# Adaptive-LayerNorm block with causal linear attention and a gated feed-forward layer

A Trainium2 kernel in raw Bass, and a series of changes to it. Each change is traced through the code, then its result is given.

The kernel normalises and modulates `x`, runs causal linear attention in chunks of 128 rows, adds the gated projection to `x`, and then runs a gated feed-forward layer on the result. Each engine has its own program, and only semaphores order the engines: a prologue prepares weights, modulation columns and the first two blocks, then `step` handles two chunks per block, then `fstep` handles feed-forward blocks. The operands of the QKV, score and output products are split into a float32r high part and a float32r remainder, and PE sums three products in PSUM. ACT evaluates activations and most high parts, DVE does subtractions, masks and sums, Pool does the inverse deviations, residual sums and some weight work, and SP issues most loads and stores. SBUF is reused by address: `stage_m2` and `wg` lie over `stage_w`, and `qpad_h` and `qpad_l` lie over the two halves of `stage_m`.

## The inputs

The reference program's inputs, by name, type and shape:

~~~text
L0_attn_x: float32 [1, 8192, 512]
L0_attn_w_qkv: float32 [1536, 512]
L0_attn_b_qkv: float32 [1536]
L0_attn_w_out: float32 [512, 512]
L0_attn_b_out: float32 [512]
L0_ffn_w_gate: int32 [1536, 512]
L0_ffn_w_up: int32 [1536, 512]
L0_ffn_w_down: int32 [512, 1536]
L0_c: float32 [1, 512]
L0_wmod: float32 [512, 3072]
~~~

## The kernel

This version passes the check below. Parts that the changes do not touch are left out, as marked.

~~~python
from contextlib import ExitStack
import concourse.bass as bass
from concourse import mybir
F32 = mybir.dt.float32
F32R = mybir.dt.float32r
I32 = mybir.dt.int32
ALU = mybir.AluOpType
ACT = mybir.ActivationFunctionType
P = 128
HD = 32
HG = P // HD
HV = HD + 1
LN_EPS = 1e-5
ATTN_EPS = 1e-6
W_SCALE = 1.0 / 127.0
W_HELD = 100.0
AX = mybir.AxisListType.X
def adaln_block(nc, x, wqkv_t, b_qk, b_v, wout_t, b_out, w_ffn, c_in, wmod_t, out):
    T, C = x.shape
    F = w_ffn.shape[0] // 3 // C
    wg_t, wu_t = (w_ffn[i * C * F:(i + 1) * C * F].rearrange("(k p n) -> p k n", p=P, n=F) for i in (0, 1))
    wd_t = w_ffn[2 * C * F:3 * C * F].rearrange("(k p n) -> p k n", p=P, n=C)
    KC = C // P
    KF = F // P
    H = C // HD
    GV = HG * HV
    CH = P
    TB = 2 * CH
    NB = T // TB
    NT = 4
    FB = NT * P
    NF = T // FB
    assert NB % 2 == 0 and NB >= 6 and NF % 2 == 0 and KC == 4 and KF % 2 == 0
    MID = 1
    SCORE_ORDER = (2, 3, 0, 1)
    TURN_AT = KF - 4
    turn_bank = (6, 7, 4, 5)
    NP = 3 * C * F // (NB * P)
# ... lines 39 to 41 left out
    x1_dram = nc.dram_tensor("x1_dram", (T, C), F32, kind="Internal").ap()
    x1_chunks = x1_dram.rearrange("(n p) c -> n p c", p=P)
    x1_blocks = x1_dram.rearrange("(n t p) c -> n p t c", p=P, t=NT)
    gates_dram = nc.dram_tensor("gates_dram", (2, C), F32, kind="Internal").ap()
    out_blocks = out.rearrange("(n t p) c -> n p t c", p=P, t=NT)
    with ExitStack() as ctx:
        def sem(name):
            return ctx.enter_context(nc.semaphore(name))
        base = (nc.sbuf_base + 63) // 64 * 64
        top = [base]
        def at(name, shape, dtype, offset):
            return nc.alloc_sbuf_tensor_at(name, shape, dtype, offset=offset)
# ... lines 54 to 60 left out
        ident = sb("ident", (P, P), F32)
        mod_cols = sb("mod_cols", (P, 4 * KC), F32)
        gb_rows = sb("gb_rows", (P, C), F32)
        neg_half = sb("neg_half", (P, NT), F32)
# ... lines 65 to 70 left out
        wqkv_at = top[0]
        wqkv_h = sb("wqkv_h", (P, KC, 3 * C), F32R)
        wqkv_l = sb("wqkv_l", (P, KC, 3 * C), F32R)
        wu = at("wu", (P, KC, F), F32R, wqkv_at)
        wd = at("wd", (P, KF, C), F32R, wqkv_at + KC * F * 4)
        wout_h = sb("wout_h", (P, KC, C), F32R)
        wout_l = sb("wout_l", (P, KC, C), F32R)
        wu_full = at("wu_full", (P, KC, F), F32, wqkv_at)
        wd_full = at("wd_full", (P, KF, C), F32, wqkv_at + KC * F * 4)
        stage_at = top[0]
        stage_w = sb("stage_w", (P, KC, 3 * C), F32)
        stage_m = sb("stage_m", (P, 2, KC, C), F32)
        stage_m2 = at("stage_m2", (P, 3, KC, C), F32, stage_at)
        wg = at("wg", (P, KC, F), F32R, stage_at)
        wg_full = at("wg_full", (P, KC, F), F32, stage_at)
        qpad_h = at("qpad_h", (P, KC, HG, CH), F32R, stage_at + KC * F * 4)
        qpad_l = at("qpad_l", (P, KC, HG, CH), F32R, stage_at + (KC * F + KC * HG * CH) * 4)
        assert KC * F == KC * 3 * C and HG * CH == C
        phase1_at = top[0]
# ... lines 90 to 119 left out
        gab_rows = sb("gab_rows", (P, C), F32)
        gates = sb("gates", (P, 4, KC), F32)
        ones_row = sb("ones_row", (P, P), F32)
        piece_at = top[0]
# ... lines 124 to 147 left out
        y = sb("y", (P, NT, C), F32)
        assert top[0] <= nc.sbuf_usable_end
        bank = [ctx.enter_context(nc.psum_tensor(f"bank{b}", (P, 512), F32)) for b in range(8)]
        state_bank = bank[4:6]
        ring = bank[6:8]
        consts_ready = sem("consts_ready")
        c_loaded = sem("c_loaded")
        bias_cols_loaded = sem("bias_cols_loaded")
        bias_rows_loaded = sem("bias_rows_loaded")
        silu_ready = sem("silu_ready")
        wmod_loaded = [sem(f"wmod_loaded{s}") for s in range(6)]
        cols_ready = sem("cols_ready")
        wqkv_loaded = [sem(f"wqkv_loaded{k}") for k in range(KC)]
        wqkv_h_ready = sem("wqkv_h_ready")
        wqkv_ready = sem("wqkv_ready")
        wqkv_mid_ready = sem("wqkv_mid_ready")
        wmod_scaled = sem("wmod_scaled")
        wmod_summed = sem("wmod_summed")
        neg_ready = sem("neg_ready")
        gab_ready = sem("gab_ready")
        gates_ready = sem("gates_ready")
        gates_stored = sem("gates_stored")
        gates_loaded = sem("gates_loaded")
        wout_loaded = sem("wout_loaded")
        wout_scaled = sem("wout_scaled")
        wout_h_ready = sem("wout_h_ready")
        wout_ready = sem("wout_ready")
        state_zeroed = sem("state_zeroed")
        setup_step = sem("setup_step")
# ... lines 177 to 185 left out
        x_turned = sem("x_turned")
        hf_ready = sem("hf_ready")
        hh_ready = sem("hh_ready")
        hl_ready = sem("hl_ready")
        qk_done = sem("qk_done")
        qk_read = sem("qk_read")
        elu_parts = sem("elu_parts")
        qk_ready = sem("qk_ready")
        k_turned = sem("k_turned")
        k_rows_ready = sem("k_rows_ready")
        v_done = sem("v_done")
        v_ready = sem("v_ready")
        pads_cleared = sem("pads_cleared")
        pad_h_ready = sem("pad_h_ready")
        pad_l_ready = sem("pad_l_ready")
        scores_done = sem("scores_done")
        masked_ready = sem("masked_ready")
        context_done = sem("context_done")
        den_ready = sem("den_ready")
        rden_ready = sem("rden_ready")
        ctx_ready = sem("ctx_ready")
        state_done = sem("state_done")
        state_ready = sem("state_ready")
        ctx_turned = sem("ctx_turned")
        ctx_h_ready = sem("ctx_h_ready")
# ... lines 211 to 252 left out
        def phase2_blocks(eng, step):
            step(0, 0, 0, True, True)
            with eng.Fori(0, (NF - 2) // 2) as j:
                step(2 * j + 1, j, 1, False, True)
                step(2 * j + 2, j + 1, 0, False, True)
            step(NF - 1, (NF - 2) // 2, 1, False, False)
        @block.sync
        def _(sp):
            def load_wmod(s, place, order):
                rows = wmod_t[s * C:(s + 1) * C].rearrange(order, p=P)
                sp.dma_start(place, rows).then_inc(wmod_loaded[s], 16)
            BY_TILE, BY_ROW = "(k p) c -> p k c", "(p k) c -> p k c"
            sp.dma_start(products[:], c_in.partition_broadcast(P)).then_inc(c_loaded, 16)
            sp.dma_start(xb[:, 0], x_blocks[0]).then_inc(x_loaded[0], 16)
            for s in range(2):
                load_wmod(s, stage_m[:, s], BY_TILE)
            for k in range(KC):
                sp.dma_start(stage_w[:, k], wqkv_t[k * P:(k + 1) * P]).then_inc(wqkv_loaded[k], 16)
                if k == 1:
                    sp.dma_start(bqk_cols[:], b_qk).then_inc(bias_cols_loaded, 16)
            sp.dma_start(xb[:, 1], x_blocks[1]).then_inc(x_loaded[1], 16)
            sp.wait_ge(cols_ready, 1)
            load_wmod(2, stage_m[:, 0], BY_ROW)
            sp.dma_start(bv_rows[:], b_v.partition_broadcast(P)).then_inc(bias_rows_loaded, 16)
            sp.dma_start(gab_rows[:], b_out.partition_broadcast(P)).then_inc(bias_rows_loaded, 16)
            sp.wait_ge(wqkv_ready, KC - 1)
            sp.wait_ge(wqkv_mid_ready, 1)
            sp.dma_start(stage_m2[:, 2], wout_t.rearrange("(k p) n -> p k n", p=P)).then_inc(wout_loaded, 16)
            for s in (3, 4):
                load_wmod(s, stage_m2[:, s - 3], BY_TILE)
            def spread_gate(i, rows):
                sp.wait_ge(gates_ready, i + 1)
                sp.dma_start(gates_dram[i].rearrange("(p k) -> p k", p=P), gates[:, i]).then_inc(gates_stored, 16)
                sp.wait_ge(gates_stored, 16 * (i + 1))
                sp.dma_start(rows, gates_dram[i].partition_broadcast(P)).then_inc(gates_loaded, 16)
            spread_gate(0, ga_rows)
            sp.wait_ge(wout_ready, 1)
            load_wmod(5, stage_m2[:, 2], BY_ROW)
            def store_x1(chunk, c):
                sp.wait_ge(x1_ready, chunk + 1)
                sp.dma_start(x1_chunks[chunk], xres[:, c]).then_inc(x1_stored[c], 16)
            def step(i, half, parity, first, has_x, has_proj):
                if not first:
                    sp.wait_ge(piece_read, 2 * i)
                sp.dma_start(piece[:], w_pieces[i]).then_inc(piece_loaded, 16)
                if has_x:
                    sp.wait_ge(xn_ready, 2 * i + 2)
                    sp.dma_start(xb[:, parity], x_blocks[i + 2]).then_inc(x_loaded[parity], 16)
                if has_proj and not has_x:
                    sp.wait_ge(xn_ready, 2 * NB)
                    sp.dma_start(x1b[0][:], x1_blocks[0]).then_inc(x1_loaded[0], 16)
                for c in range(2):
                    if not first:
                        sp.wait_ge(x1_stored[c], 16 * i)
                    sp.dma_start(xres[:, c], x_chunks[2 * i + c]).then_inc(xres_loaded[c], 16)
                    if c == 1:
                        store_x1(2 * i, 0)
                    elif not first:
                        store_x1(2 * i - 1, 1)
                if first:
                    spread_gate(1, gb_rows[:])
# ... lines 314 to 318 left out
            def fstep(b, half, parity, first, has_next):
                sp.wait_ge(y_ready, NT * b + NT)
                sp.dma_start(out_blocks[b], y[:]).then_inc(y_stored, 16)
            def fstep_load(b, parity):
                sp.dma_start(x1b[parity][:], x1_blocks[b + 2]).then_inc(x1_loaded[parity], 16)
# ... lines 324 to 336 left out
        def _(pool):
# ... lines 338 to 349 left out
            def rstd_of(m):
                pool.wait_ge(stats_ready, 2 * m + 2)
                pool.tensor_tensor(var_eps[:, 0:2], mean_var[:, 0:2, 1], eps_cols[:, 0:2], ALU.add).then_inc(var_ready, 1)
                pool.wait_ge(var_ready, m + 1)
                pool.tensor_tensor(rstd[:, 0:2], var_eps[:, 0:2], neg_half[:, 0:2], ALU.pow).then_inc(rstd_ready, 1)
            def f_rstd_of(b):
                pool.wait_ge(f_stats, NT * b + NT)
                pool.tensor_tensor(var_eps[:], mean_var[:, :, 1], eps_cols[:], ALU.add).then_inc(f_var, 1)
                pool.wait_ge(f_var, b + 1)
                pool.tensor_tensor(rstd[:], var_eps[:], neg_half[:], ALU.pow).then_inc(f_rstd, 1)
            def residual(chunk, loads, c):
                pool.wait_ge(xres_loaded[c], 16 * loads)
                if isinstance(chunk, int) and chunk == 0:
                    pool.wait_ge(gab_ready, 1)
                pool.tensor_tensor(xres[:, c], xres[:, c], gab_rows[:], ALU.add).then_inc(xres_ready, 1)
            def scale_wmod(s):
                pool.wait_ge(wmod_loaded[s], 16)
                pool.tensor_tensor(stage_m2[:, s - 3], stage_m2[:, s - 3],
                                   silu_rows[:].unsqueeze(1).broadcast_to((P, KC, C)), ALU.mult).then_inc(wmod_scaled, 1)
            rstd_of(0)
            pool.wait_ge(wqkv_h_ready, MID + 1)
            pool.tensor_tensor(wqkv_l[:, MID], stage_w[:, MID], wqkv_h[:, MID].bitcast(F32), ALU.subtract)\
                .then_inc(wqkv_mid_ready, 1)
            rstd_of(1)
            pool.wait_ge(silu_ready, 1)
            scale_wmod(3)
            scale_wmod(4)
            def step(i, half, parity, first, has_x, has_proj):
                if not has_proj:
                    pool.wait_ge(v_done, 2 * NB)
                    pool.dma_start(wu[:], wu_t).then_inc(wu_loaded, 16)
                    pool.dma_start(wd[:], wd_t).then_inc(wd_loaded, 16)
                if first:
                    scale_wmod(5)
                residual(2 * i, i + 1, 0)
                if has_x:
                    rstd_of(i + 2)
                elif has_proj:
                    f_rstd_of(0)
                residual(2 * i + 1, i + 1, 1)
                if first:
                    pool.wait_ge(wmod_summed, 3 * KC)
                    pool.dma_start(wg[:], wg_t).then_inc(wg_loaded, 16)
            phase1_blocks(pool, step)
# ... lines 394 to 404 left out
        def _(act):
            act.wait_ge(c_loaded, 16)
            act.activation(silu_rows[:], products[:], ACT.Silu).then_inc(silu_ready, 1)
            def turn_in(m, banks=ring):
                for u in range(2):
                    act.wait_ge(x_turned, 2 * m + u + 1)
                    if u == 0:
                        act.wait_ge(hl_ready, 2 * m)
                    for q in range(2):
                        k = 2 * u + q
                        act.activation(hf[:, k], banks[u][:, q * TB:(q + 1) * TB], ACT.Identity,
                                       bias=mod_cols[:, k:k + 1],
                                       scale=mod_cols[:, KC + k:KC + k + 1]).then_inc(hf_ready, 1)
            def turn_in_first():
                for u in range(2):
                    act.wait_ge(x_turned, u + 1)
                    for q in range(2):
                        k = 2 * u + q
                        act.activation(hf[:, k], ring[u][:, q * TB:(q + 1) * TB], ACT.Identity,
                                       bias=mod_cols[:, k:k + 1],
                                       scale=mod_cols[:, KC + k:KC + k + 1]).then_inc(hf_ready, 1)
            def elu(n, g, b):
                act.wait_ge(qk_done, 4 * n + g + 1)
                if g >= 2:
                    act.wait_ge(qk_ready, 4 * n + g - 1)
                for s in range(2):
                    act.activation(e_part[:, g % 2, s], ring[b][:, s * TB:(s + 1) * TB], ACT.Relu,
                                   bias=neg_bqk_cols[:, s * KC + g:s * KC + g + 1], scale=-1.0)
                for s in range(2):
                    last = act.activation(r_part[:, g % 2, s], ring[b][:, s * TB:(s + 1) * TB], ACT.Relu,
                                          bias=bqk_cols[:, s * KC + g:s * KC + g + 1])
                last.then_inc(qk_read, 1)
                act.wait_ge(qk_read, 4 * n + g + 1)
                act.activation(e_part[:, g % 2], e_part[:, g % 2], ACT.Exp, scale=-1.0).then_inc(elu_parts, 1)
            def k_in(n, u, from_bank, parity):
                act.wait_ge(k_turned, 2 * n + u + 1)
                act.activation(k_rows[:, parity, :, 2 * u:2 * u + 2, :],
                               from_bank[:, :].rearrange("p (g c d) -> p c g d", g=2, c=2), ACT.Copy)\
                   .then_inc(k_rows_ready, 1)
            def spread_high(chunk, parity, c):
                for j in range(HG):
                    rows = slice(HD * j, HD * (j + 1))
                    act.activation(qpad_h[rows, :, j], qk[rows, parity, :, 0, c * CH:(c + 1) * CH], ACT.Copy)
                act.activation(k_h[:], qk[:, parity, :, 1, c * CH:(c + 1) * CH], ACT.Copy).then_inc(pad_h_ready, 1)
            def ctx_split(chunk, c, from_bank):
                act.wait_ge(ctx_turned, chunk + 1)
                act.activation(ctx_h[:, c], from_bank[:, :].rearrange("p (k t) -> p k t", k=KC), ACT.Copy)\
                   .then_inc(ctx_h_ready, 1)
            def wqkv_high(k):
                act.wait_ge(wqkv_loaded[k], 16)
                act.activation(wqkv_h[:, k], stage_w[:, k], ACT.Copy).then_inc(wqkv_h_ready, 1)
            wqkv_high(0)
            act.wait_ge(cols_ready, 1)
            turn_in_first()
            for k in range(1, KC):
                wqkv_high(k)
            act.wait_ge(bias_cols_loaded, 16)
            act.wait_ge(neg_ready, 1)
            for g in range(3):
                elu(0, g, g % 2)
            k_in(0, 0, bank[0], 0)
            elu(0, 3, 1)
            turn_in(1, bank[2:4])
            act.wait_ge(pads_cleared, 1)
            act.wait_ge(qk_ready, 4)
            spread_high(0, 0, 0)
            k_in(0, 1, bank[1], 0)
            act.wait_ge(wout_scaled, 1)
            act.activation(wout_h[:], stage_m2[:, 2], ACT.Copy).then_inc(wout_h_ready, 1)
            def sum_wmod():
                for s, cols in ((3, mod_cols[:, 2 * KC:3 * KC]), (4, mod_cols[:, 3 * KC:4 * KC]), (5, gates[:, 1])):
                    act.wait_ge(wmod_scaled, s - 2)
                    for k in range(KC):
                        act.activation(stage_m2[:, s - 3, k], stage_m2[:, s - 3, k], ACT.Copy,
                                       accum_out=cols[:, k:k + 1]).then_inc(wmod_summed, 1)
            def step(i, half, parity, first, has_x, has_proj):
                if not first:
                    ctx_split(2 * i - 1, 1, ring[0])
                if has_proj:
                    elu(i + 1, 0, 1)
                act.wait_ge(scores_done, 8 * i + 4)
                spread_high(2 * i + 1, parity, 1)
                if has_proj:
                    elu(i + 1, 1, 0)
                    elu(i + 1, 2, 1)
                    elu(i + 1, 3, 0)
                    k_in(i + 1, 0, ring[0], 1 - parity)
                if first:
                    sum_wmod()
                if has_proj:
                    act.wait_ge(scores_done, 8 * i + 8)
                    act.wait_ge(qk_ready, 4 * i + 8)
                    spread_high(2 * i + 2, 1 - parity, 0)
                if not has_proj:
                    for k in range(KC - 1):
                        turn_in_block0(k)
                ctx_split(2 * i, 0, ring[1])
                if not has_proj:
                    turn_in_block0(KC - 1)
                if has_proj:
                    k_in(i + 1, 1, ring[0], 1 - parity)
                if has_x:
                    turn_in(i + 2)
            def turn_in_block0(k):
                act.wait_ge(f_turned, k + 1)
                if k == 0:
                    act.wait_ge(piece_read, 2 * NB)
                else:
                    act.wait_ge(f_l, k)
                act.activation(gf_first[:], ring[0][:], ACT.Identity, bias=mod_cols[:, 2 * KC + k:2 * KC + k + 1],
                               scale=mod_cols[:, 3 * KC + k:3 * KC + k + 1]).then_inc(f_mod, 1)
            phase1_blocks(act, step)
            def f_turn_in(b, pair):
                for k in (2 * pair, 2 * pair + 1):
                    act.wait_ge(f_turned, KC * b + k + 1)
                    act.wait_ge(f_l, KC * b + k - 1)
                    act.activation(gf[:, k % 2], bank[turn_bank[k]][:], ACT.Identity,
                                   bias=mod_cols[:, 2 * KC + k:2 * KC + k + 1],
                                   scale=mod_cols[:, 3 * KC + k:3 * KC + k + 1]).then_inc(f_mod, 1)
            def silu(b, k):
                act.wait_ge(gu_done, KF * b + k + 1)
                if not (isinstance(b, int) and b == 0 and k < 2):
                    act.wait_ge(hid_ready, KF * b + k - 1)
                act.activation(sil[:, k % 2], bank[4 + 2 * (k % 2)][:], ACT.Silu, scale=W_SCALE)\
                   .then_inc(sil_ready, 1)
            def hid_split(b, k):
                act.wait_ge(hid_ready, KF * b + k + 1)
                if not (isinstance(b, int) and b == 0 and k < 4):
                    act.wait_ge(down_k, KF * b + k - 3)
                act.activation(hid_h[:, k % 4], hid[:, k % 2], ACT.Copy).then_inc(hid_h_ready, 1)
            def fstep(b, half, parity, first, has_next):
                silu(b, 0)
                if first:
                    ctx_split(2 * NB - 1, 1, bank[2])
                for k in range(KF):
                    if k == TURN_AT and has_next:
# ... lines 541 to 547 left out
        def _(dve):
            def normalise(m, loads, parity):
                dve.wait_ge(x_loaded[parity], 16 * loads)
                for t in range(2):
                    dve.bn_stats(bn[:, t], xb[:, parity, t]).then_inc(bn_done, 1)
                dve.wait_ge(bn_done, 2 * m + 2)
                dve.memset(wait_pad[:], 0.0)
                for t in range(2):
                    dve.bn_aggr(mean_var[:, t], bn[:, t]).then_inc(stats_ready, 1)
            def normalise2(m, parity):
                dve.wait_ge(rstd_ready, m + 1)
                if not (isinstance(m, int) and m == 0):
                    dve.wait_ge(x_turned, 2 * m)
                for t in range(2):
                    dve.tensor_scalar(xn[:, t], xb[:, parity, t], mean_var[:, t, 0:1], rstd[:, t:t + 1],
                                      ALU.subtract, ALU.mult).then_inc(xn_ready, 1)
            def split_h(m):
                if not (isinstance(m, int) and m == 0):
                    dve.wait_ge(v_done, 2 * m)
                for u in range(2):
                    k = slice(2 * u, 2 * u + 2)
                    dve.wait_ge(hf_ready, 4 * m + 2 * u + 2)
                    dve.tensor_copy(hh[:, k], hf[:, k]).then_inc(hh_ready, 1)
                    dve.wait_ge(hh_ready, 2 * m + u + 1)
                    dve.tensor_tensor(hl[:, k], hf[:, k], hh[:, k].bitcast(F32), ALU.subtract).then_inc(hl_ready, 1)
            def elu_sum(n, g, parity):
                dve.wait_ge(elu_parts, 4 * n + g + 1)
                dve.tensor_tensor(qk[:, parity, g], e_part[:, g % 2], r_part[:, g % 2], ALU.add)\
                   .then_inc(qk_ready, 1)
            def values(n, c, parity, b):
                dve.wait_ge(v_done, 2 * n + c + 1)
                dve.tensor_tensor(v_rows[:, parity, c].rearrange("p (h e) -> p h e", e=HV)[:, :, 0:HD],
                                  ring[b][:, :].rearrange("p (h e) -> p h e", e=HD),
                                  bv_rows[:].rearrange("p (h e) -> p h e", e=HD), ALU.add).then_inc(v_ready, 1)
            def mask_scores(chunk):
                for n, g in enumerate(SCORE_ORDER):
                    dve.wait_ge(scores_done, 4 * chunk + n + 1)
                    dve.tensor_tensor(masked[:, g], bank[g][:, :].rearrange("p (j t) -> p j t", j=HG),
                                      causal[:].unsqueeze(1).broadcast_to((P, HG, CH)), ALU.mult)\
                       .then_inc(masked_ready, 1)
            def spread_low(chunk, parity, c):
                dve.wait_ge(pad_h_ready, chunk + 1)
                for j in range(HG):
                    rows = slice(HD * j, HD * (j + 1))
                    dve.tensor_tensor(qpad_l[rows, :, j], qk[rows, parity, :, 0, c * CH:(c + 1) * CH],
                                      qpad_h[rows, :, j].bitcast(F32), ALU.subtract)
                dve.tensor_tensor(k_l[:], qk[:, parity, :, 1, c * CH:(c + 1) * CH], k_h[:].bitcast(F32),
                                  ALU.subtract).then_inc(pad_l_ready, 1)
            def context(chunk):
                dve.wait_ge(context_done, chunk + 1)
                half_h = H // 2
                for u in range(2):
                    rows = bank[u][:, 0:half_h * HV].rearrange("p (h e) -> p h e", e=HV)
                    last = dve.tensor_scalar(den[:, u * half_h:(u + 1) * half_h], rows[:, :, HD], ATTN_EPS, None, ALU.add)
                last.then_inc(den_ready, 1)
# ... lines 603 to 607 left out
                for u in range(2):
                    rows = bank[u][:, 0:half_h * HV].rearrange("p (h e) -> p h e", e=HV)
                    last = dve.tensor_tensor(
                        ctx_rows[:, u * half_h * HD:(u + 1) * half_h * HD].rearrange("p (h e) -> p h e", e=HD),
# ... lines 612 to 614 left out
            def mask_state():
                for u in range(2):
                    last = dve.tensor_tensor(state[:, 2 * u:2 * u + 2],
                                             state_bank[u][:, 0:2 * GV].rearrange("p (g e) -> p g e", g=2),
                                             head_mask[:].unsqueeze(1).broadcast_to((P, 2, GV)), ALU.mult)
                last.then_inc(state_ready, 1)
            def ctx_low(chunk, c, from_bank):
                dve.wait_ge(ctx_h_ready, chunk + 1)
                dve.tensor_tensor(ctx_l[:, c], from_bank[:, :].rearrange("p (k t) -> p k t", k=KC),
                                  ctx_h[:, c].bitcast(F32), ALU.subtract).then_inc(ctx_l_ready, 1)
            def add_residual(chunk, c, from_bank):
                dve.wait_ge(out_done, chunk + 1)
                dve.wait_ge(xres_ready, chunk + 1)
                dve.tensor_tensor(xres[:, c], from_bank[:], xres[:, c], ALU.add).then_inc(x1_ready, 1)
# ... lines 629 to 636 left out
            def weights_held():
                dve.wait_ge(ends_ready, 2 * NB + 1)
                dve.tensor_scalar(w_held[:, 0:1], w_ends[:, 0:1], W_HELD, None, ALU.is_le).then_inc(bounds_ready, 1)
                dve.tensor_scalar(w_held[:, 1:2], w_ends[:, 1:2], -W_HELD, None, ALU.is_ge).then_inc(bounds_ready, 1)
                dve.wait_ge(bounds_ready, 2)
                dve.tensor_tensor(w_held[:, 2:3], w_held[:, 0:1], w_held[:, 1:2], ALU.mult).then_inc(held_ready, 1)
# ... lines 643 to 650 left out
            def f_normalise(b, parity):
# ... lines 652 to 657 left out
                for t in range(NT):
                    dve.tensor_scalar(x1n[:, t], x1b[parity][:, t], mean_var[:, t, 0:1], rstd[:, t:t + 1],
                                      ALU.subtract, ALU.mult).then_inc(f_norm, 1)
            steps = [0]
            def link(ins):
                steps[0] += 1
                ins.then_inc(setup_step, 1)
                dve.wait_ge(setup_step, steps[0])
# ... lines 666 to 669 left out
            link(last)
            def modulate(s, wm, cols):
                dve.wait_ge(wmod_loaded[s], 16)
                for k in range(KC):
                    link(dve.scalar_tensor_tensor(out=products[:], in0=wm(k), scalar=1.0, in1=silu_rows[:],
                                                  op0=ALU.mult, op1=ALU.mult, accum_out=cols[:, k:k + 1]))
            def gate(i):
                g, sgn, mag = gates[:, i], gates[:, 2], gates[:, 3]
                link(dve.tensor_scalar(sgn, g, 0.0, 2.0, ALU.is_ge, ALU.mult))
                link(dve.tensor_scalar(sgn, sgn, -1.0, None, ALU.add))
                link(dve.tensor_scalar(mag, g, -1.0, 0.25, ALU.mult, ALU.max))
                link(dve.tensor_tensor(mag, g, mag, ALU.max))
                return dve.tensor_tensor(g, sgn, mag, ALU.mult)
            def wqkv_low(k):
                dve.wait_ge(wqkv_h_ready, k + 1)
                dve.tensor_tensor(wqkv_l[:, k], stage_w[:, k], wqkv_h[:, k].bitcast(F32), ALU.subtract)\
                   .then_inc(wqkv_ready, 1)
            normalise(0, 1, 0)
            dve.wait_ge(silu_ready, 1)
            modulate(0, lambda k: stage_m[:, 0, k], mod_cols[:, 0:KC])
            normalise2(0, 0)
            modulate(1, lambda k: stage_m[:, 1, k], mod_cols[:, KC:2 * KC])
            dve.tensor_scalar(mod_cols[:, KC:2 * KC], mod_cols[:, KC:2 * KC], 1.0, None, ALU.add)\
               .then_inc(cols_ready, 1)
            wqkv_low(0)
            split_h(0)
            dve.memset(qpad_l[:].bitcast(F32), 0.0)
            wqkv_low(2)
            wqkv_low(3)
            dve.wait_ge(bias_cols_loaded, 16)
            dve.tensor_scalar(neg_bqk_cols[:], bqk_cols[:], -1.0, None, ALU.mult).then_inc(neg_ready, 1)
            normalise(1, 1, 1)
            normalise2(1, 1)
            modulate(2, lambda k: stage_m[:, 0, k], gates[:, 0])
            gate(0).then_inc(gates_ready, 1)
            elu_sum(0, 0, 0)
            dve.memset(qpad_h[:].bitcast(F32), 0.0).then_inc(pads_cleared, 1)
            elu_sum(0, 1, 0)
            elu_sum(0, 2, 0)
            dve.wait_ge(state_zeroed, 1)
            mask_state()
            elu_sum(0, 3, 0)
            spread_low(0, 0, 0)
            dve.wait_ge(bias_rows_loaded, 32)
            values(0, 0, 0, 0)
            values(0, 1, 0, 1)
            dve.wait_ge(gates_loaded, 16)
            dve.wait_ge(wout_loaded, 16)
            dve.tensor_tensor(stage_m2[:, 2], stage_m2[:, 2], ga_rows.unsqueeze(1).broadcast_to((P, KC, C)), ALU.mult)\
               .then_inc(wout_scaled, 1)
            dve.tensor_tensor(gab_rows[:], gab_rows[:], ga_rows, ALU.mult).then_inc(gab_ready, 1)
            split_h(1)
            dve.wait_ge(wout_h_ready, 1)
            dve.tensor_tensor(wout_l[:], stage_m2[:, 2], wout_h[:].bitcast(F32), ALU.subtract).then_inc(wout_ready, 1)
            def finish_modulation():
                dve.wait_ge(wmod_summed, 3 * KC)
                link(dve.tensor_scalar(mod_cols[:, 3 * KC:4 * KC], mod_cols[:, 3 * KC:4 * KC], 1.0, None, ALU.add))
                link(gate(1))
                dve.tensor_scalar(gates[:, 1], gates[:, 1], W_SCALE, W_SCALE, ALU.mult, ALU.mult)\
                   .then_inc(gates_ready, 1)
            def step(i, half, parity, first, has_x, has_proj):
                other = 1 - parity
                if not first:
                    ctx_low(2 * i - 1, 1, ring[0])
                mask_scores(2 * i)
                if has_proj:
                    elu_sum(i + 1, 0, other)
                spread_low(2 * i + 1, parity, 1)
                if has_proj:
                    elu_sum(i + 1, 1, other)
                if has_x:
                    normalise(i + 2, half + 2, parity)
                elif has_proj:
                    f_stats_of(0, 1, 0)
                piece_range(i)
                if not has_proj:
                    weights_held()
                if has_proj:
                    elu_sum(i + 1, 2, other)
                context(2 * i)
                if has_proj:
                    elu_sum(i + 1, 3, other)
                dve.wait_ge(state_done, 2 * i + 1)
                mask_state()
                if not first:
                    add_residual(2 * i - 1, 1, ring[1])
                if not has_proj:
                    split_block0(0)
                mask_scores(2 * i + 1)
                if has_x:
                    normalise2(i + 2, parity)
                elif has_proj:
                    f_normalise(0, 0)
                else:
                    split_block0(1)
                    split_block0(2)
                if has_proj:
                    values(i + 1, 0, other, 1)
                    values(i + 1, 1, other, 0)
                ctx_low(2 * i, 0, ring[1])
                if has_proj:
                    spread_low(2 * i + 2, other, 0)
                if not has_proj:
                    copy_count()
                    split_block0(3)
                add_residual(2 * i, 0, ring[1])
                context(2 * i + 1)
                if first:
                    finish_modulation()
                if has_x:
                    split_h(i + 2)
                if has_proj:
                    dve.wait_ge(state_done, 2 * i + 2)
                    mask_state()
            def split_block0(k):
# ... lines 785 to 790 left out
                dve.wait_ge(f_h, k + 1)
                dve.tensor_tensor(low[:, k], gf_first[:], high[:, k].bitcast(F32), ALU.subtract).then_inc(f_l, 1)
            def copy_count():
                dve.wait_ge(count_done, 1)
                dve.tensor_copy(count[0:1, :], state_bank[0][0:1, 0:1]).then_inc(count_ready, 1)
            phase1_blocks(dve, step)
            def f_split(b, parity, pair):
# ... lines 798 to 800 left out
                for k in (2 * pair, 2 * pair + 1):
                    dve.wait_ge(f_mod, KC * b + k + 1)
                    dve.tensor_copy(high[:, k], gf[:, k % 2]).then_inc(f_h, 1)
                    dve.wait_ge(f_h, KC * b + k + 1)
                    dve.tensor_tensor(low[:, k], gf[:, k % 2], high[:, k].bitcast(F32), ALU.subtract)\
                       .then_inc(f_l, 1)
            def hidden(b, k):
                dve.wait_ge(sil_ready, KF * b + k + 1)
                if not (isinstance(b, int) and b == 0 and k < 2):
                    dve.wait_ge(hid_l_ready, KF * b + k - 1)
                dve.tensor_tensor(hid[:, k % 2], bank[5 + 2 * (k % 2)][:], sil[:, k % 2], ALU.mult)\
                   .then_inc(hid_ready, 1)
            def hid_low(b, k):
                dve.wait_ge(hid_h_ready, KF * b + k + 1)
                dve.tensor_tensor(hid_l[:, k % 4], hid[:, k % 2], hid_h[:, k % 4].bitcast(F32), ALU.subtract)\
                   .then_inc(hid_l_ready, 1)
            def scale_down(b):
                dve.wait_ge(down_k, KF * b + KF)
                if not (isinstance(b, int) and b == 0):
                    dve.wait_ge(y_stored, 16 * b)
                for t in range(NT):
                    dve.tensor_tensor(y[:, t], bank[t][:], gb_rows[:], ALU.mult).then_inc(scaled, 1)
            def add_x1(b, parity):
                for t in range(NT):
                    dve.wait_ge(scaled, NT * b + t + 1)
                    dve.tensor_tensor(y[:, t], y[:, t], x1b[parity][:, t], ALU.add).then_inc(y_ready, 1)
            def fstep(b, half, parity, first, has_next):
                other = 1 - parity
                hidden(b, 0)
                if first:
                    ctx_low(2 * NB - 1, 1, bank[2])
                for k in range(KF):
                    if k == TURN_AT and has_next:
# ... lines 834 to 852 left out
        def _(pe):
            def turn_x(m, u, banks=ring):
                for q in range(2):
                    for t in range(2):
                        k = 2 * u + q
                        last = pe.transpose(banks[u][:, q * TB + t * P:q * TB + (t + 1) * P],
                                            xn[:, t, k * P:(k + 1) * P], ident[:])
                last.then_inc(x_turned, 1)
            hs = (hh, hl, hh)
            ws = (wqkv_h, wqkv_h, wqkv_l)
            def qk_matmul(g, d, b):
                s, r = d // 12, d % 12
                k, q = r // 3, r % 3
                last = pe.matmul(ring[b][:, s * TB:(s + 1) * TB], ws[q][:, k, s * C + g * P:s * C + (g + 1) * P],
                                 hs[q][:, k], start=(r == 0), stop=(r == 11))
                if d == 23:
                    last.then_inc(qk_done, 1)
# ... lines 870 to 875 left out
            def turn_k(n, u, to_bank, parity):
                pe.wait_ge(qk_ready, 4 * n + 2 * u + 2)
                for q in range(2):
                    for c in range(2):
                        last = pe.transpose(to_bank[:, (2 * q + c) * P:(2 * q + c + 1) * P],
                                            qk[:, parity, 2 * u + q, 1, c * CH:(c + 1) * CH], ident[:])
                last.then_inc(k_turned, 1)
            def scores(chunk, places):
                for n in places:
# ... lines 885 to 889 left out
                    for q in range(3):
                        last = pe.matmul(bank[g][:], (k_h, k_h, k_l)[q][:, g],
                                         (qpad_h, qpad_l, qpad_h)[q][:, g].rearrange("p j t -> p (j t)"),
                                         start=(q == 0), stop=(q == 2))
                    last.then_inc(scores_done, 1)
            def from_state(chunk, parity, c):
                pe.wait_ge(masked_ready, 4 * chunk + 4)
                pe.wait_ge(state_ready, chunk + 1)
                for g in range(KC):
                    pe.matmul(bank[g // 2][:, (g % 2) * GV:(g % 2 + 1) * GV], qk[:, parity, g, 0, c * CH:(c + 1) * CH],
                              state[:, g], start=(g % 2 == 0), stop=False, skip_group_check=True)
            def context_matmul(chunk, parity, c, n):
                g, j = n // HG, n % HG
                u = n // (H // 2)
                at_col = (n % (H // 2)) * HV
                last = pe.matmul(bank[u][:, at_col:at_col + HV], masked[:, g, j], v_rows[:, parity, c, n * HV:(n + 1) * HV],
                                 start=False, stop=(n % (H // 2) == H // 2 - 1), skip_group_check=True)
                if n == H - 1:
# ... lines 908 to 914 left out
            def turn_ctx(chunk, to_bank):
                pe.wait_ge(ctx_ready, chunk + 1)
                for k in range(KC):
                    last = pe.transpose(to_bank[:, k * P:(k + 1) * P], ctx_rows[:, k * P:(k + 1) * P], ident[:])
                last.then_inc(ctx_turned, 1)
            def out_matmul(c, d, to_bank):
                k, q = d // 3, d % 3
                last = pe.matmul(to_bank[:, :], (ctx_h, ctx_l, ctx_h)[q][:, c, k], (wout_h, wout_h, wout_l)[q][:, k],
                                 start=(d == 0), stop=(d == 11))
                if d == 11:
                    last.then_inc(out_done, 1)
# ... lines 926 to 934 left out
            pe.wait_ge(hf_ready, 4)
            for g in range(4):
                if g >= 2:
                    pe.wait_ge(qk_read, g - 1)
                for d in range(24):
                    if g == 0 and d < 12 and d % 3 == 0:
                        k = d // 3
                        if k == MID:
                            pe.wait_ge(wqkv_mid_ready, 1)
                        else:
                            pe.wait_ge(wqkv_ready, k + (k < MID))
                    qk_matmul(g, d, g % 2)
                if g == 2:
                    turn_k(0, 0, bank[0], 0)
                    pe.wait_ge(xn_ready, 4)
                    for u in range(2):
                        turn_x(1, u, bank[2:4])
            for c in range(2):
                pe.wait_ge(qk_read, 3 + c)
                for d in range(12):
                    v_matmul(c, d, c)
                if c == 0:
                    turn_k(0, 1, bank[1], 0)
            pe.wait_ge(k_rows_ready, 2)
            pe.wait_ge(hf_ready, 8)
            def step(i, half, parity, first, has_x, has_proj):
                n, other = i + 1, 1 - parity
                scores(2 * i, (0, 1))
                if not first:
                    if has_proj:
# ... lines 965 to 1035 left out
                if first:
                    pe.wait_ge(wout_ready, 1)
                for h in range(H):
                    context_matmul(2 * i + 1, parity, 1, h)
# ... lines 1040 to 1130 left out
_IN_ORDER = ("x", "wqkv_t", "b_qk", "b_v", "wout_t", "b_out", "w_ffn", "c_in", "wmod_t")
def kernel(**inputs):
# ... lines 1133 to 1138 left out
    C = x.shape[2]
# ... lines 1140 to 1153 left out
    for name in _IN_ORDER:
        a = _np.ascontiguousarray(laid[name])
        arrays[f"in_{name}"] = a
        args.append(nc.dram_tensor(f"in_{name}", a.shape, _mybir.dt.from_np(a.dtype), kind="ExternalInput").ap())
    out = nc.dram_tensor("out_x", laid["x"].shape, _mybir.dt.float32, kind="ExternalOutput").ap()
# ... lines 1159 to 1162 left out
~~~

## The check

Each version is built for the chip and then run in the instruction-level simulator with its race detector on. The run must end, and the outputs must be finite and agree with the reference within bounds. A version can fail by a data race (a PSUM bank conflict among them), a semaphore race, a deadlock, NaN or inf, wrong values, a read of memory that it has not written, or a refusal by the build. The simulator fills memory that was never written with NaN and refuses most reads of bytes that still belong to an earlier tile.

## Change 1, to the kernel above

~~~diff
--- before.py
+++ after.py
@@ -195,7 +195,8 @@
         k_rows_ready = sem("k_rows_ready")
         v_done = sem("v_done")
         v_ready = sem("v_ready")
-        pads_cleared = sem("pads_cleared")
+        pad_h_cleared = sem("pad_h_cleared")
+        pad_l_cleared = sem("pad_l_cleared")
         pad_h_ready = sem("pad_h_ready")
         pad_l_ready = sem("pad_l_ready")
         scores_done = sem("scores_done")
@@ -370,6 +371,8 @@
             pool.wait_ge(wqkv_h_ready, MID + 1)
             pool.tensor_tensor(wqkv_l[:, MID], stage_w[:, MID], wqkv_h[:, MID].bitcast(F32), ALU.subtract)\
                 .then_inc(wqkv_mid_ready, 1)
+            pool.wait_ge(cols_ready, 1)
+            pool.memset(qpad_l[:].bitcast(F32), 0.0).then_inc(pad_l_cleared, 1)
             rstd_of(1)
             pool.wait_ge(silu_ready, 1)
             scale_wmod(3)
@@ -460,23 +463,23 @@
                 wqkv_high(k)
             act.wait_ge(bias_cols_loaded, 16)
             act.wait_ge(neg_ready, 1)
-            for g in range(3):
+            for g in range(4):
                 elu(0, g, g % 2)
             k_in(0, 0, bank[0], 0)
-            elu(0, 3, 1)
             turn_in(1, bank[2:4])
-            act.wait_ge(pads_cleared, 1)
+            act.wait_ge(pad_h_cleared, 1)
             act.wait_ge(qk_ready, 4)
             spread_high(0, 0, 0)
             k_in(0, 1, bank[1], 0)
+            def sum_wmod(s, cols):
+                act.wait_ge(wmod_scaled, s - 2)
+                for k in range(KC):
+                    act.activation(stage_m2[:, s - 3, k], stage_m2[:, s - 3, k], ACT.Copy,
+                                   accum_out=cols[:, k:k + 1]).then_inc(wmod_summed, 1)
+            sum_wmod(3, mod_cols[:, 2 * KC:3 * KC])
             act.wait_ge(wout_scaled, 1)
             act.activation(wout_h[:], stage_m2[:, 2], ACT.Copy).then_inc(wout_h_ready, 1)
-            def sum_wmod():
-                for s, cols in ((3, mod_cols[:, 2 * KC:3 * KC]), (4, mod_cols[:, 3 * KC:4 * KC]), (5, gates[:, 1])):
-                    act.wait_ge(wmod_scaled, s - 2)
-                    for k in range(KC):
-                        act.activation(stage_m2[:, s - 3, k], stage_m2[:, s - 3, k], ACT.Copy,
-                                       accum_out=cols[:, k:k + 1]).then_inc(wmod_summed, 1)
+            sum_wmod(4, mod_cols[:, 3 * KC:4 * KC])
             def step(i, half, parity, first, has_x, has_proj):
                 if not first:
                     ctx_split(2 * i - 1, 1, ring[0])
@@ -490,7 +493,7 @@
                     elu(i + 1, 3, 0)
                     k_in(i + 1, 0, ring[0], 1 - parity)
                 if first:
-                    sum_wmod()
+                    sum_wmod(5, gates[:, 1])
                 if has_proj:
                     act.wait_ge(scores_done, 8 * i + 8)
                     act.wait_ge(qk_ready, 4 * i + 8)
@@ -693,7 +696,6 @@
                .then_inc(cols_ready, 1)
             wqkv_low(0)
             split_h(0)
-            dve.memset(qpad_l[:].bitcast(F32), 0.0)
             wqkv_low(2)
             wqkv_low(3)
             dve.wait_ge(bias_cols_loaded, 16)
@@ -703,12 +705,13 @@
             modulate(2, lambda k: stage_m[:, 0, k], gates[:, 0])
             gate(0).then_inc(gates_ready, 1)
             elu_sum(0, 0, 0)
-            dve.memset(qpad_h[:].bitcast(F32), 0.0).then_inc(pads_cleared, 1)
             elu_sum(0, 1, 0)
+            dve.memset(qpad_h[:].bitcast(F32), 0.0).then_inc(pad_h_cleared, 1)
             elu_sum(0, 2, 0)
             dve.wait_ge(state_zeroed, 1)
             mask_state()
             elu_sum(0, 3, 0)
+            dve.wait_ge(pad_l_cleared, 1)
             spread_low(0, 0, 0)
             dve.wait_ge(bias_rows_loaded, 32)
             values(0, 0, 0, 0)
@@ -944,7 +947,7 @@
                         else:
                             pe.wait_ge(wqkv_ready, k + (k < MID))
                     qk_matmul(g, d, g % 2)
-                if g == 2:
+                if g == 3:
                     turn_k(0, 0, bank[0], 0)
                     pe.wait_ge(xn_ready, 4)
                     for u in range(2):
~~~

The change moves the zeroing of `qpad_l` to Pool behind its own semaphore, moves `turn_k(0, 0, ...)` and its ACT consumer one group later, and runs `sum_wmod` in three separate calls. Two things are to be checked: whether Pool's memset of `qpad_l` falls after the last read of `stage_m[:, 1]` and before `spread_low(0, 0, 0)`, and whether the reordered PE, ACT and DVE waits form no cycle.

`qpad_l` starts `(KC * F + KC * HG * CH) * 4` bytes past `stage_at`, which are the bytes of `stage_m[:, 1]`. `modulate(1, ...)` reads that half on DVE in four instructions, each passed to `link`, which waits for its completion. The `tensor_scalar` that increments `cols_ready` follows them. Pool waits for `cols_ready` before its memset, so the reads are over. The memset increments `pad_l_cleared`, and DVE waits for 1 before `spread_low(0, 0, 0)`.

PE posts `qk_done` 4 with the last matmul of group 3, before `turn_k(0, 0, bank[0], 0)`, so ACT's `elu(0, 3, 1)` never waits behind that transpose. Both need `qk_ready` 2, which `elu_sum(0, 1, 0)` gives. ACT next waits for `k_turned` 1, which needs nothing more, and for `x_turned` 4, which needs `xn_ready` 4 from `normalise2(1, 1)`, earlier on DVE. `pad_h_cleared` and `qk_ready` 4 come from DVE before it waits for `pad_h_ready`.

`sum_wmod(3, ...)` and `sum_wmod(4, ...)` need only Pool's two prologue scalings. The three calls still give `wmod_summed` 12 increments, so no circle forms.

Verdict: it passes the check.

Result: the version passed the check.

## Change 2, on top of change 1

This one passes the check and is taken as given; a later change starts from it.

~~~diff
--- before.py
+++ after.py
@@ -13,7 +13,7 @@
 LN_EPS = 1e-5
 ATTN_EPS = 1e-6
 W_SCALE = 1.0 / 127.0
-W_HELD = 100.0
+W_HELD = 4096.0
 AX = mybir.AxisListType.X
 def adaln_block(nc, x, wqkv_t, b_qk, b_v, wout_t, b_out, w_ffn, c_in, wmod_t, out):
     T, C = x.shape
@@ -157,7 +157,7 @@
         silu_ready = sem("silu_ready")
         wmod_loaded = [sem(f"wmod_loaded{s}") for s in range(6)]
         cols_ready = sem("cols_ready")
-        wqkv_loaded = [sem(f"wqkv_loaded{k}") for k in range(KC)]
+        wqkv_loaded = [sem(f"wqkv_loaded{k}") for k in range(KC + 1)]
         wqkv_h_ready = sem("wqkv_h_ready")
         wqkv_ready = sem("wqkv_ready")
         wqkv_mid_ready = sem("wqkv_mid_ready")
@@ -268,15 +268,17 @@
             for s in range(2):
                 load_wmod(s, stage_m[:, s], BY_TILE)
             for k in range(KC):
-                sp.dma_start(stage_w[:, k], wqkv_t[k * P:(k + 1) * P]).then_inc(wqkv_loaded[k], 16)
+                sp.dma_start(stage_w[:, k, 0:2 * C], wqkv_t[k * P:(k + 1) * P, 0:2 * C]).then_inc(wqkv_loaded[k], 16)
                 if k == 1:
                     sp.dma_start(bqk_cols[:], b_qk).then_inc(bias_cols_loaded, 16)
             sp.dma_start(xb[:, 1], x_blocks[1]).then_inc(x_loaded[1], 16)
+            sp.dma_start(stage_w[:, :, 2 * C:3 * C], wqkv_t.rearrange("(k p) n -> p k n", p=P)[:, :, 2 * C:3 * C])\
+              .then_inc(wqkv_loaded[KC], 16)
             sp.wait_ge(cols_ready, 1)
             load_wmod(2, stage_m[:, 0], BY_ROW)
             sp.dma_start(bv_rows[:], b_v.partition_broadcast(P)).then_inc(bias_rows_loaded, 16)
             sp.dma_start(gab_rows[:], b_out.partition_broadcast(P)).then_inc(bias_rows_loaded, 16)
-            sp.wait_ge(wqkv_ready, KC - 1)
+            sp.wait_ge(wqkv_ready, KC)
             sp.wait_ge(wqkv_mid_ready, 1)
             sp.dma_start(stage_m2[:, 2], wout_t.rearrange("(k p) n -> p k n", p=P)).then_inc(wout_loaded, 16)
             for s in (3, 4):
@@ -369,7 +371,8 @@
                                    silu_rows[:].unsqueeze(1).broadcast_to((P, KC, C)), ALU.mult).then_inc(wmod_scaled, 1)
             rstd_of(0)
             pool.wait_ge(wqkv_h_ready, MID + 1)
-            pool.tensor_tensor(wqkv_l[:, MID], stage_w[:, MID], wqkv_h[:, MID].bitcast(F32), ALU.subtract)\
+            pool.tensor_tensor(wqkv_l[:, MID, 0:2 * C], stage_w[:, MID, 0:2 * C],
+                               wqkv_h[:, MID, 0:2 * C].bitcast(F32), ALU.subtract)\
                 .then_inc(wqkv_mid_ready, 1)
             pool.wait_ge(cols_ready, 1)
             pool.memset(qpad_l[:].bitcast(F32), 0.0).then_inc(pad_l_cleared, 1)
@@ -455,22 +458,25 @@
                    .then_inc(ctx_h_ready, 1)
             def wqkv_high(k):
                 act.wait_ge(wqkv_loaded[k], 16)
-                act.activation(wqkv_h[:, k], stage_w[:, k], ACT.Copy).then_inc(wqkv_h_ready, 1)
+                part = slice(0, 2 * C)
+                if k == KC:
+                    k, part = slice(0, KC), slice(2 * C, 3 * C)
+                act.activation(wqkv_h[:, k, part], stage_w[:, k, part], ACT.Copy).then_inc(wqkv_h_ready, 1)
             wqkv_high(0)
             act.wait_ge(cols_ready, 1)
             turn_in_first()
-            for k in range(1, KC):
+            for k in range(1, KC + 1):
                 wqkv_high(k)
             act.wait_ge(bias_cols_loaded, 16)
             act.wait_ge(neg_ready, 1)
             for g in range(4):
                 elu(0, g, g % 2)
-            k_in(0, 0, bank[0], 0)
-            turn_in(1, bank[2:4])
             act.wait_ge(pad_h_cleared, 1)
             act.wait_ge(qk_ready, 4)
             spread_high(0, 0, 0)
-            k_in(0, 1, bank[1], 0)
+            turn_in(1, bank[2:4])
+            for u in range(2):
+                k_in(0, u, bank[u], 0)
             def sum_wmod(s, cols):
                 act.wait_ge(wmod_scaled, s - 2)
                 for k in range(KC):
@@ -685,7 +691,10 @@
                 return dve.tensor_tensor(g, sgn, mag, ALU.mult)
             def wqkv_low(k):
                 dve.wait_ge(wqkv_h_ready, k + 1)
-                dve.tensor_tensor(wqkv_l[:, k], stage_w[:, k], wqkv_h[:, k].bitcast(F32), ALU.subtract)\
+                part = slice(0, 2 * C)
+                if k == KC:
+                    k, part = slice(0, KC), slice(2 * C, 3 * C)
+                dve.tensor_tensor(wqkv_l[:, k, part], stage_w[:, k, part], wqkv_h[:, k, part].bitcast(F32), ALU.subtract)\
                    .then_inc(wqkv_ready, 1)
             normalise(0, 1, 0)
             dve.wait_ge(silu_ready, 1)
@@ -701,6 +710,7 @@
             dve.wait_ge(bias_cols_loaded, 16)
             dve.tensor_scalar(neg_bqk_cols[:], bqk_cols[:], -1.0, None, ALU.mult).then_inc(neg_ready, 1)
             normalise(1, 1, 1)
+            wqkv_low(KC)
             normalise2(1, 1)
             modulate(2, lambda k: stage_m[:, 0, k], gates[:, 0])
             gate(0).then_inc(gates_ready, 1)
@@ -952,6 +962,7 @@
                     pe.wait_ge(xn_ready, 4)
                     for u in range(2):
                         turn_x(1, u, bank[2:4])
+            pe.wait_ge(wqkv_ready, KC)
             for c in range(2):
                 pe.wait_ge(qk_read, 3 + c)
                 for d in range(12):
~~~

## Change 3, on top of change 2

~~~diff
--- before.py
+++ after.py
@@ -483,9 +483,6 @@
                     act.activation(stage_m2[:, s - 3, k], stage_m2[:, s - 3, k], ACT.Copy,
                                    accum_out=cols[:, k:k + 1]).then_inc(wmod_summed, 1)
             sum_wmod(3, mod_cols[:, 2 * KC:3 * KC])
-            act.wait_ge(wout_scaled, 1)
-            act.activation(wout_h[:], stage_m2[:, 2], ACT.Copy).then_inc(wout_h_ready, 1)
-            sum_wmod(4, mod_cols[:, 3 * KC:4 * KC])
             def step(i, half, parity, first, has_x, has_proj):
                 if not first:
                     ctx_split(2 * i - 1, 1, ring[0])
@@ -495,6 +492,11 @@
                 spread_high(2 * i + 1, parity, 1)
                 if has_proj:
                     elu(i + 1, 1, 0)
+                if first:
+                    act.wait_ge(wout_scaled, 1)
+                    act.activation(wout_h[:], stage_m2[:, 2], ACT.Copy).then_inc(wout_h_ready, 1)
+                    sum_wmod(4, mod_cols[:, 3 * KC:4 * KC])
+                if has_proj:
                     elu(i + 1, 2, 1)
                     elu(i + 1, 3, 0)
                     k_in(i + 1, 0, ring[0], 1 - parity)
@@ -726,14 +728,17 @@
             dve.wait_ge(bias_rows_loaded, 32)
             values(0, 0, 0, 0)
             values(0, 1, 0, 1)
+            split_h(1)
             dve.wait_ge(gates_loaded, 16)
             dve.wait_ge(wout_loaded, 16)
             dve.tensor_tensor(stage_m2[:, 2], stage_m2[:, 2], ga_rows.unsqueeze(1).broadcast_to((P, KC, C)), ALU.mult)\
                .then_inc(wout_scaled, 1)
             dve.tensor_tensor(gab_rows[:], gab_rows[:], ga_rows, ALU.mult).then_inc(gab_ready, 1)
-            split_h(1)
-            dve.wait_ge(wout_h_ready, 1)
-            dve.tensor_tensor(wout_l[:], stage_m2[:, 2], wout_h[:].bitcast(F32), ALU.subtract).then_inc(wout_ready, 1)
+            dve.wait_ge(gab_ready, 1)
+            def wout_low():
+                dve.wait_ge(wout_h_ready, 1)
+                dve.tensor_tensor(wout_l[:], stage_m2[:, 2], wout_h[:].bitcast(F32), ALU.subtract)\
+                   .then_inc(wout_ready, 1)
             def finish_modulation():
                 dve.wait_ge(wmod_summed, 3 * KC)
                 link(dve.tensor_scalar(mod_cols[:, 3 * KC:4 * KC], mod_cols[:, 3 * KC:4 * KC], 1.0, None, ALU.add))
@@ -750,6 +755,8 @@
                 spread_low(2 * i + 1, parity, 1)
                 if has_proj:
                     elu_sum(i + 1, 1, other)
+                if first:
+                    wout_low()
                 if has_x:
                     normalise(i + 2, half + 2, parity)
                 elif has_proj:
~~~

The change moves ACT's `wout_h` copy and `sum_wmod(4, ...)`, and DVE's `wout_l` subtraction, into the first `step`, and runs `split_h(1)` earlier. Two things are to be checked: whether the waits on `wout_scaled`, `wout_h_ready` and `wout_ready` form no cycle across the engines in that step, and whether `stage_m2[:, 2]` keeps the scaled weights until both halves of the split have read it.

DVE posts `wout_scaled` in its prologue, which needs nothing that ACT posts in its step, so ACT's wait there is met. ACT's copy directly follows `elu(1, 1, 0)`; DVE's `wout_low` directly follows `elu_sum(1, 1, other)`, which waited for that same `elu`. ACT therefore posts `wout_h_ready` without needing DVE again, and `sum_wmod(4, ...)` needs only Pool's prologue scalings. SP holds back its step loads until `wout_ready`, but DVE's work before `wout_low` concerns blocks 0 and 1, loaded in the prologue. On PE, `from_state(1, ...)` opens the banks that `context_matmul` only adds to, so it precedes the wait for `wout_ready`. It waits for `masked_ready` 8, and `mask_scores(1)` stands behind `wout_low` on DVE. No circle closes.

`stage_m2[:, 2]` is scaled in place before `wout_scaled`, read by ACT's copy, then by `wout_low`, which waits for `wout_h_ready` and posts `wout_ready` on completion. SP issues `load_wmod(5, ...)` into that slot only after `wout_ready` 1. Sums 3 and 4 use slots 0 and 1, so both readers see scaled weights.

Verdict: it passes the check.

Result: the version passed the check.

## Change 4, to the kernel above

~~~diff
--- before.py
+++ after.py
@@ -693,7 +693,6 @@
                .then_inc(cols_ready, 1)
             wqkv_low(0)
             split_h(0)
-            dve.memset(qpad_l[:].bitcast(F32), 0.0)
             wqkv_low(2)
             wqkv_low(3)
             dve.wait_ge(bias_cols_loaded, 16)
~~~

The change removes DVE's memset of `qpad_l` and leaves the memset of `qpad_h` and its `pads_cleared` increment in place. Two things are to be checked: whether every element of `qpad_l` that `scores` reads and `spread_low` does not write is zero, and whether the last read of `stage_m[:, 1]` is ordered before the first write of `spread_low` to the same bytes.

`spread_low` writes `qpad_l[rows, :, j]` with `rows` of 32 partitions for each of four `j`. On any partition that is one slot in four: 512 of the 2048 elements. The other 1536 lie off the diagonal, and the removed memset was their only write. `scores` passes all of `qpad_l[:, g]` to the matmul with `q == 1`, 128 partitions by 512 columns. `qpad_l` occupies the bytes of `stage_m[:, 1]`, so those elements still hold the modulation weights loaded by `load_wmod(1, ...)`.

The second place is in order: `modulate(1, ...)` reads `stage_m[:, 1]` in four instructions, each completed by `link`, long before `spread_low(0, 0, 0)` on DVE. The memset of `qpad_h` covers only `stage_m[:, 0]`, and `pads_cleared` speaks for that half alone.

The first `scores(0, ...)` therefore reads bytes of `qpad_l` that still belong to `stage_m`, which the simulator refuses. On a chip the leftover weights would multiply the keys of the other heads and enter the scores, giving wrong values.

Verdict: it reads memory that it has not written, or goes out of bounds.

Result: the version read memory that it had not written, or went out of bounds.

~~~text
RuntimeError: Attempt to read data for sbuf tensor qpad_l_73 (id: 30) accessed memory that's potentially conflicting with
  - stage_m_68 (line 53, 
~~~
